# A change to a kernel

A Trainium2 kernel in raw Bass. Each change is traced through the code before it is run; then its result is given, and at the end why.

## The inputs

The reference program's inputs, by name, type and shape:

~~~text
L0_attn_x: float32 [8, 512, 128]
L0_attn_W_rvk: float32 [384, 128]
L0_attn_W_out: float32 [128, 128]
L0_attn_time_decay: float32 [128]
L0_attn_time_first: float32 [128]
L0_ffn_Win: float32 [128, 64]
L0_ffn_bin_: float32 [64]
L0_ffn_W1: float32 [64, 16]
L0_ffn_b1: float32 [64, 16]
L0_ffn_W2: float32 [64, 16]
L0_ffn_b2: float32 [64]
L0_ffn_Wout: float32 [64, 128]
L0_ffn_bout: float32 [128]
L0_c: float32 [8, 128]
L0_wmod: float32 [128, 768]
L1_attn_W_Q: float32 [128, 128]
L1_attn_W_K: float32 [128, 128]
L1_attn_W_V: float32 [128, 128]
L1_attn_W_O: float32 [128, 128]
L1_ffn_w_g: float32 [8, 128]
L1_ffn_c_fc: float32 [8, 128, 512]
L1_ffn_c_proj: float32 [8, 512, 128]
L1_c: float32 [8, 128]
L1_wmod: float32 [128, 768]
L2_attn_W_in: float32 [128, 128]
L2_attn_b_in: float32 [128]
L2_attn_W_qkva: float32 [2048, 128]
L2_attn_b_qkva: float32 [2048]
L2_attn_W_y: float32 [128, 512]
L2_attn_b_y: float32 [128]
L2_attn_W_out: float32 [128, 128]
L2_attn_b_out: float32 [128]
L2_attn_h0_re: float32 [8, 32, 32]
L2_attn_h0_im: float32 [8, 32, 32]
L2_ffn_gate_w: float32 [2, 128]
L2_ffn_w1: float32 [2, 128, 512]
L2_ffn_b1: float32 [2, 512]
L2_ffn_w2: float32 [2, 512, 128]
L2_ffn_b2: float32 [2, 128]
L2_ffn_sw1: float32 [128, 512]
L2_ffn_sb1: float32 [512]
L2_ffn_sw2: float32 [512, 128]
L2_ffn_sb2: float32 [128]
L2_c: float32 [8, 128]
L2_wmod: float32 [128, 768]
L3_attn_Wq: float32 [128, 1024]
L3_attn_Wk: float32 [128, 1024]
L3_attn_Wv: float32 [128, 256]
L3_attn_Wa: float32 [128, 8]
L3_attn_Wb: float32 [128, 8]
L3_attn_Wg: float32 [128, 256]
L3_attn_Wo: float32 [256, 128]
L3_attn_A_log: float32 [8]
L3_attn_dt_bias: float32 [8]
L3_attn_conv_q: float32 [1024, 4]
L3_attn_conv_k: float32 [1024, 4]
L3_attn_conv_v: float32 [256, 4]
L3_attn_o_norm_w: float32 [32]
L3_ffn_W_r: float32 [128, 128]
L3_ffn_W_k: float32 [128, 128]
L3_ffn_W_v: float32 [128, 128]
L3_ffn_mu_r: float32 [128]
L3_ffn_mu_k: float32 [128]
L3_c: float32 [8, 128]
L3_wmod: float32 [128, 768]
~~~

## The kernel

This version passes the check below. Parts that the changes do not touch are left out, as marked.

~~~python
from contextlib import ExitStack
import numpy as np
import concourse.bass as bass
from concourse import mybir
F32 = mybir.dt.float32
U32 = mybir.dt.uint32
ALU = mybir.AluOpType
ACT = mybir.ActivationFunctionType
AX = mybir.AxisListType
C = 128
B = 8
T = 512
# ... lines 13 to 18 left out
    def __init__(self, steps, stage, counts, unit=1):
        self.steps, self.stage, self.counts, self.unit, self.n = steps, stage, counts, unit, 0
# ... lines 21 to 25 left out
    def at(self, name):
        return self.counts.get((self.stage, self.steps.name, name), 1)
# ... lines 28 to 30 left out
        self.ps = self.stack.enter_context(nc.psum_tensor("ps", [128, 8, 512], F32))
# ... lines 32 to 85 left out
def place(k, a, names, stack):
    for name in names:
        k.w[name] = k.sb("w_" + name, list(a[name].shape), a[name].dtype, stack)
def load(k, a, group, stack):
    place(k, a, GROUPS[group], stack)
# ... lines 91 to 98 left out
def load_weights(k, a):
    nc = k.nc
    place(k, a, GROUPS["all"], k.stack)
# ... lines 102 to 107 left out
    place(k, a, GROUPS["modulation"], scope)
# ... lines 109 to 183 left out
def layer0(k, q1, k1, v1, qbar, kbar):
    nc = k.nc
    with ExitStack() as s:
# ... lines 187 to 194 left out
        P = [k.ps[:, i, :] for i in range(8)]
# ... lines 196 to 696 left out
        bank = lambda l, i: k.ps[:, 2 * l + i, :]
# ... lines 698 to 833 left out
def experts(k, h1, gate_rows, h_rows, batches):
# ... lines 835 to 837 left out
    with ExitStack() as s:
# ... lines 839 to 844 left out
        with nc.Block() as block:
# ... lines 846 to 888 left out
            def _(e):
                def up(n):
# ... lines 891 to 906 left out
                up(0)
                for n in range(N):
                    if n + 1 < N:
                        up(n + 1)
                    down(n)
        k.end()
R, I = 1, 2
KI, KR = 0, 1
LOG_MIN = -19.0
def gla(k, a, gate_rows, h_rows):
    nc = k.nc
    with ExitStack() as s:
# ... lines 919 to 942 left out
        S, S2 = sb("S", [C, 2, 4, 2, 32]), sb("S2", [C, 256])
        y = sb("y", [C, 2, 2, T])
        P = [k.ps[:, i, :] for i in range(8)]
# ... lines 946 to 962 left out
        ORDER = (("copy", 0), ("keys", 0), ("scores", (0, 0)), ("turn", "decays"), ("scores", (0, 1)), ("scores", (0, 2)), ("scores", (0, 3)), ("gains", 0),
                 ("make", "center"), ("root", 0), ("up", 0), ("down", -4), ("sums", 0), ("states", 0), ("make", "spread"), ("up", 1), ("down", -3),
                 ("up", 2), ("down", -2), ("make", "normed"),
                 ("scores", (1, 0)), ("outputs", (0, 0)), ("up", 3), ("turn", "run0"), ("scores", (1, 1)), ("outputs", (0, 1)), ("down", -1),
                 ("scores", (1, 2)), ("outputs", (0, 2)), ("scores", (1, 3)), ("outputs", (0, 3)), ("outputs", (0, 4)), ("turn", "run1"), ("turn", "values"),
                 ("gains", 1), ("root", 1), ("up", 4), ("down", 0), ("sums", 1), ("states", 1), ("make", "hidden"), ("up", 5), ("down", 1), ("make", "gate"),
                 ("scores", (2, 0)), ("outputs", (1, 0)), ("up", 6), ("turn", "blocks"), ("scores", (2, 1)), ("outputs", (1, 1)), ("down", 2),
                 ("scores", (2, 2)), ("outputs", (1, 2)), ("make", "gated"), ("scores", (2, 3)), ("outputs", (1, 3)), ("outputs", (1, 4)), ("gains", 2),
                 ("root", 2), ("up", 7), ("down", 3), ("sums", 2), ("states", 2), ("make", "decay"), ("up", 8), ("down", 4), ("turn", "carry"), ("up", 9),
                 ("down", 5),
                 ("scores", (3, 0)), ("outputs", (2, 0)), ("make", "query"), ("scores", (3, 1)), ("outputs", (2, 1)), ("up", 10), ("down", 6),
                 ("turn", "turned"), ("scores", (3, 2)), ("outputs", (2, 2)), ("make", "key"), ("scores", (3, 3)), ("outputs", (2, 3)), ("outputs", (2, 4)),
                 ("gains", 3), ("up", 11), ("down", 7), ("make", "units"), ("sums", 3), ("states", 3), ("root", 3), ("turn", "split"), ("up", 12),
                 ("down", 8), ("outputs", (3, 0)), ("outputs", (3, 1)), ("outputs", (3, 2)), ("outputs", (3, 3)), ("outputs", (3, 4)), ("out", "hidden"),
                 ("up", 13), ("down", 9), ("out", "gate"), ("up", 14), ("down", 10), ("turn", "negate"), ("up", 15), ("down", 11), ("make", "logs"),
                 ("out", "gated"), ("out", "last"), ("down", 12), ("down", 13), ("down", 14), ("down", 15), ("residual", 0))
        MLP = ("root", "up", "down", "residual")
# ... lines 980 to 991 left out
        def units():
# ... lines 993 to 1006 left out
            with nc.Block() as block:
# ... lines 1008 to 1044 left out
                def _(e):
# ... lines 1046 to 1055 left out
                    def scores(which):
# ... lines 1057 to 1065 left out
                        for part, j, n_ in ((part, j, n_) for part in range(2) for j in range(4) for n_ in range(3)):
                            h4 = (turn_ + n_ // 2) % 4
                            t, r_ = slice(i * C + 32 * j, i * C + 32 * j + 32), ts(h4, 32)
                            keys_, planes = (K[n_][r_, KR, t], slice(1, 3)) if part == 0 else (K[n_][r_, KI, t], slice(0, 2))
                            col = 64 * h4 + (256 if n_ == 1 else 0)
                            scored = P[n_ // 2][ts(j, 32), col:col + 64].rearrange("p (r x) -> p r x", r=2)
                            ins = e.matmul(later(scored, n_), keys_, queries(n_, planes, r_, 4 * i + j),
                                           start=(turn_ == 0 and part == 0 and n_ != 1), stop=(part == 1),
                                           tile_position=(32 * h4, 32 * j), skip_group_check=True)
                        ins.then_inc(pe.steps, pe.did(now(f"s{i}{turn_}")))
                    def gains(i):
# ... lines 1077 to 1080 left out
                        for j in range(4):
# ... lines 1082 to 1085 left out
                            for part, h4 in ((part, h4) for part in range(2) for h4 in range(4)):
                                ins = e.matmul(P[1][ts(h4, 32), 256 + j * 64:320 + j * 64], KT[rows, (KR, KI)[part], i, ts(h4, 32)],
                                               V[rows, i, 4 * c["sg"] + h4, (slice(32, 96), slice(0, 64))[part]], start=(part == 0), stop=(part == 1),
                                               tile_position=(32 * j, 32 * h4))
                        ins.then_inc(pe.steps, pe.did(now(f"g{i}")))
                    def outputs(which):
# ... lines 1092 to 1101 left out
                        if turn_ < 4:
                            for part, second, bank in ((part, second, bank) for part in range(2) for second in range(2) for bank in range(2)):
                                j, h4 = (turn_ + bank) % 4, 2 * bank + second
                                rows, t = ts(j, 32), slice(i * C + 32 * j, i * C + 32 * j + 32)
                                ins = e.matmul(P[4 + bank][ts(second, 64), t], V[rows, i, 4 * c["sg"] + h4, (slice(32, 96), slice(0, 64))[part]],
                                               S[rows, i % 2, h4, part, :], start=(turn_ == 0 and part == 0), stop=False,
                                               tile_position=(32 * j, 64 * second), skip_group_check=True)
                        else:
                            for j, part, h4 in ((j, part, h4) for j in range(4) for part in range(2) for h4 in (0, 2, 1, 3)):
                                t = slice(i * C + 32 * j, i * C + 32 * j + 32)
                                ins = e.matmul(P[4 + h4 // 2][ts(h4 % 2, 64), t], H(4 * i + j, c["sg"])[ts(h4, 32), (slice(32, 96), slice(0, 64))[part]],
                                               qs(c["sg"])[ts(h4, 32), part, t], start=False, stop=(part == 1),
# ... lines 1114 to 1165 left out
                    def up(i):
# ... lines 1167 to 1189 left out
                    in_turn(keys=keys, scores=scores, gains=gains, outputs=outputs, turn=turn, make=make, out=out, up=up, down=down)
                @block.scalar
                def _(e):
# ... lines 1193 to 1284 left out
                    def up(i):
# ... lines 1286 to 1291 left out
                    in_turn(copy=copy, keys=keys, make=make, turn=turn, out=out, up=up)
# ... lines 1293 to 1492 left out
def routed_mlp(k, batches):
    nc = k.nc
    with ExitStack() as s:
# ... lines 1496 to 1501 left out
        P = [k.ps[:, i, :] for i in range(8)]
# ... lines 1503 to 1607 left out
def delta_rule(k):
    nc = k.nc
    TAPS, NH, NT = 4, 8, 4
    with ExitStack() as s:
# ... lines 1612 to 1627 left out
        S = k.sb("d_S", [C, NH, 32], stack=s)
# ... lines 1629 to 1632 left out
        F, X, W = (k.sb("d_" + n, [C, 2, 4, 32], stack=s) for n in ("F", "X", "W"))
        rv, zz, ze, o1 = (k.sb("d_" + n, [C, 2, 4, 32], stack=s) for n in ("r", "zz", "ze", "o1"))
        P = [k.ps[:, i, :] for i in range(8)]
        q = small
        mlp_h, mlp_t, masked = k.sb("m_h2", [C, T], stack=s), k.sb("m_t2", [C, T], stack=s), k.sb("m_masked2", [C, T], stack=s)
        rect = k.sb("m_r2", [C, 2, T // 2], stack=s)
        dw, gate_w, bias = k.sb("m_dw2", [C, 1], stack=s), k.sb("m_gate2", [C, C], stack=s), k.sb("m_bias2", [C, 1], stack=s)
        FIRST, GROUPS = 2, [(p_, half, pair) for p_ in (2, 0, 1) for half in range(2) for pair in range(2)]
        pe, act, dve, pool, dma = k.stage("delta_start")
        with nc.Block() as block:
            @block.scalar
            def _(e):
                e.activation(neg_a[:], k.w["A_log"][:], ACT.Exp).then_inc(act.steps, act.did("a"))
            @block.vector
            def _(e):
                e.memset(hp2[:, :, 0:3], 0.0).then_inc(dve.steps, dve.did())
                for j in range(TAPS):
                    e.tensor_tensor(w_v[:, j], k.w["Wv3"][:], k.w["conv_v"][:, j], ALU.mult).then_inc(dve.steps, dve.did())
                e.tensor_tensor(dw[:], k.w["gate_w2"][:, 1:2], k.w["gate_w2"][:, 0:1], ALU.subtract).then_inc(dve.steps, dve.did())
                e.wait_ge(dve.steps, dve.n)
                e.tensor_copy(gate_w[:], dw[:, 0:1].to_broadcast([C, C])).then_inc(dve.steps, dve.did())
                e.tensor_reduce(bias[:], k.w["b2_2"][:], AX.X, ALU.add).then_inc(dve.steps, dve.did())
                e.wait_ge(act.steps, act.at("a"))
                e.tensor_scalar(neg_a[:], neg_a[:], -1.0, None, ALU.mult).then_inc(dve.steps, dve.did())
        k.end()
        f2 = lambda ap: ap.rearrange("p h t -> p (h t)")
        v4 = lambda ap: ap.rearrange("p (h t) -> p h t", h=4)
        inv, mk, few = v4(P[0][:, 0:128]), P[1], P[3]
        bank = lambda i: P[2]
        squares = lambda x: sq[:, x % 4]
        INVERT = [("x", 0)] + [(step, l) for l in range(1, 4) for step in "fx"] + [("f", 4), ("y", 4)]
        SOLVE = [("state", 0), ("solve", 0)] + [(step, j) for j in range(1, 4) for step in ("before", "solve")] + [("finish", 0)]
        MAKE = {0: 0, 3: 1, 6: 2}
        NI = len(INVERT)
        NU, TU = 2 * B, NT * NI
        def pieces_at():
            at = {}
            def put(u, turn, *piece, place=2):
                at.setdefault((TU * u + turn, place), []).append((u,) + piece)
            for turn in range(-6 * NI, NU * TU, NI):
                put(0, turn - 1, "table", 0)
            for u in range(NU):
                if u % 2 == 0:
                    for turn, x in ((-55, 1), (-54, 2), (-52, 3)):
                        put(u, turn, "norm", x)
                for turn, piece in ((-36, ("small", 0)), (-35, ("gate", 0)), (-33, ("gate", 1)), (-30, ("gate", 2)), (-24, ("gate", 3)), (-24, ("gate", 4))):
                    put(u, turn, *piece)
                for x in range(5):
                    put(u, x - 9, "norms", x)
                for x in range(32):
                    turn = NI * (x // 8) - 50 + x % 8
                    if x % 8 == 0:
                        put(u, turn - 1, "taps", x)
                    elif x % 8 == 4:
                        put(u, turn, "taps", x)
                for x in range(8):
                    for j in range(TAPS):
                        put(u, NI * (x // 2) - (50, 45)[x % 2] + (0, 0, 1, (3, 2)[x % 2])[j], "conv", TAPS * x + j, place=(1 if j == 0 else 2))
                for x in range(8):
                    put(u, NI * (x // 2) - 46 + 4 * (x % 2), "taps_done", x, place=(1 if x % 2 == 0 else 2))
                    put(u, NI * (x // 2) - 42 + 2 * (x % 2), "squares", x)
                for x in range(NT):
                    put(u, NI * x - 14, "values", x)
                    put(u, NI * x - 13, "values_done", x)
                    put(u, NI * x - 3, "scale", x)
                put(u, 16, "weigh", 0)
                for x in range(NT - 1):
                    put(u, NI * x - 11, "keys", x)
                    put(u, NI * x - 10, "keys_done", x)
                for turn, x in ((9, 0), (11, 1), (12, 2), (13, 3)):
                    put(u, TU + turn, "rms", x)
                if u % 2:
                    for turn, x in ((14, 0), (15, 1), (16, 2)):
                        put(u, TU + turn, "out", x)
            for b in range(FIRST, B):
                for w in range(2 + 1 + len(GROUPS)):
                    turn = TU * 2 * (b - FIRST) + 12 + NI * (w // 2) + (2, 6)[w % 2]
                    if w == 0:
                        steps = ((0, 1, "center"), (0, 2, "square"))
                    elif w == 1:
                        steps = ((0, 1, "mean"), (1, 1, "root"), (2, 2, "normed"), (4, 2, "h"))
# ... lines 1714 to 1720 stand in the diff
                        put(0, turn + later, "mlp", (b, w, step), place=place)
            return at
        def mlp_reads(dve, act, u, run):
            n = 4 * u + run // 2 - 8 + run % 2
            b, w = FIRST + n // 8, 2 * (n % 8) + 1 - run % 2
            if n < 0 or b >= B or w >= 3 + len(GROUPS):
                return None
            return (act, act.at(f"m{b}copy")) if w == 0 else (act, act.at(f"m{b}ln")) if w == 1 else (dve, dve.at(f"m{b}mask0" if w == 2 else f"m{b}part{w}"))
        def run_before(b, w):
            n = 8 * (b - FIRST) + 6 + w // 2 + w % 2
            return f"u{n // 4}conv{TAPS * (2 * (n % 4) + 1 - w % 2) + 3}"
        def all_units(name):
            st = pe, act, dve, pool, dma = k.stage(name)
            tmp = OT
            at = pieces_at()
            chunk = lambda u, i: f"u{u}c{i}"
            def in_turn(make, invert, solve, prepare):
                first, last = min(at)[0], max(at)[0]
                for turn in range(first, max(last, NU * TU + len(SOLVE)) + 1):
                    u, i, step = turn // TU, turn % TU // NI, turn % NI
                    for piece in at.get((turn, 0), ()):
                        prepare(*piece)
                    if turn >= 0 and step < len(SOLVE) and 0 < turn // NI <= NU * NT:
                        n = turn // NI - 1
                        solve(n // NT, n % NT, *SOLVE[step])
                    n = turn // NI + 1
                    if step in MAKE and 0 <= n < NU * NT:
                        make(n // NT, n % NT, MAKE[step])
                    for piece in at.get((turn, 1), ()):
                        prepare(*piece)
                    if 0 <= turn < NU * TU:
                        invert(u, i, *INVERT[step])
                    for piece in at.get((turn, 2), ()):
                        prepare(*piece)
            ring, order = {}, []
            def note(u, what, x):
                if what == "norm" and x < 3 or what in ("small", "values", "keys", "out") or (what, x) == ("gate", 2):
                    ring[u, what, x] = len(order)
                    order.append((u, what, x))
            in_turn(lambda *a: None, lambda *a: None, lambda *a: None, note)
            ring_bank = lambda u, what, x: P[6 + ring[u, what, x] % 2]
            tap_bank = lambda run: P[4 + run % 2]
            def emptied(e, u, what, x):
                n = ring[u, what, x] - 2
                if n < 0:
                    return
                v, was, y = order[n]
                on_dve = {("norm", 1): "nh", ("small", 0): "abread", ("gate", 2): "gc", ("out", 2): "x"}
                if (was, y) in on_dve:
                    e.wait_ge(dve.steps, dve.at(f"u{v}" + on_dve[was, y]))
                else:
                    done = {"values": f"values{y}", "keys": f"keys{y}", "out": f"oT{y}", "norm": "nln"}[was]
                    e.wait_ge(act.steps, act.at(f"u{v}{done}"))
            with nc.Block() as block:
                @block.tensor
                def _(e):
                    def make(u, c, part):
                        n, g, t = chunk(u, c), u % 2, ts(c, C)
                        if part == 0:
                            if c == 0:
                                e.wait_ge(dve.steps, dve.at(f"u{u}g"))
                            if (u, c) > (0, 0):
                                e.wait_ge(dve.steps, dve.at("A" + (chunk(u, c - 1) if c else chunk(u - 1, 3))))
                            for h in range(4):
                                ins = e.matmul(mk[:, ts(h, C)], q["g"][:, c, 4 * g + h:4 * g + h + 1].to_broadcast([C, C]), k.w["upto3"][:], start=True, stop=True)
                            ins.then_inc(pe.steps, pe.did(f"gb{n}"))
                        else:
                            if c == 0 and part == 1:
                                e.wait_ge(act.steps, act.at(f"u{u}run7"))
                            e.wait_ge(dve.steps, dve.at((f"d{n}", f"P{n}")[part - 1]))
                            for h in range(4):
                                H = 4 * (u % 3) + h
                                ins = e.matmul(mk[:, ts(h, C)], QK[:, 1, H, t], QK[:, part - 1, H, t], start=True, stop=True)
                            ins.then_inc(pe.steps, pe.did((f"kq{n}", f"kk{n}")[part - 1]))
                    def products(stationary, moving):
                        for h in range(4):
                            for j in range(4):
                                rows = ts(j, 32)
                                ins = e.matmul(inv[rows, h], stationary[rows, h], moving[rows, h], start=True, stop=True, tile_position=(32 * j, 32 * j))
                        return ins
# ... lines 1801 to 1851 left out
                    def mlp(b, w, step):
                        place, bank_ = f"m{b}w{w}", P[5 - w % 2]
                        if w < 3 or step == "up0":
# ... lines 1855 to 1863 left out
                        elif step in ("up0", "up1"):
                            (p_, half, pair), j = GROUPS[w - 3], int(step[2])
                            if j:
                                e.wait_ge(act.steps, act.at(f"{place}relu0"))
# ... lines 1868 to 1872 left out
                            e.matmul(bank_[:, 0:256], k.w["w1_2"][:, p_, ts(2 * pair + j, C)], moving, start=True, stop=True,
                                     skip_group_check=True).then_inc(pe.steps, pe.did(place + step))
                        elif step in ("down0", "down1"):
                            (p_, half, pair), j = GROUPS[w - 3], int(step[4])
                            e.wait_ge(act.steps, act.at(f"{place}relu{j}"))
                            e.matmul(bank_[:, 256:512], k.w["w2_2"][:, p_, 2 * pair + j, :], rect[:, j], start=(j == 0), stop=(j == 1),
                                     skip_group_check=True).then_inc(pe.steps, pe.did(place + step))
# ... lines 1880 to 1941 left out
                            ins.then_inc(pe.steps, pe.did(f"{tag}keys{x}"))
                        elif what == "out":
                            emptied(e, u, "out", x)
                            b = ring_bank(u, "out", x)
                            if x < 2:
                                e.wait_ge(dve.steps, dve.at(tag + "normed"))
                                for i in range(NT):
                                    ins = e.transpose(b[:, ts(i, C)], O[:, i, ts(x, 4)].rearrange("p h x -> p (h x)"), k.w["ident"][:])
                                ins.then_inc(pe.steps, pe.did(f"{tag}oT{x}"))
                            else:
                                e.wait_ge(act.steps, act.at(f"{tag}oT1"))
                                for half in range(2):
                                    ins = e.matmul(b, k.w["Wo3"][:, half, :], OT[:, half], start=(half == 0), stop=(half == 1))
                                ins.then_inc(pe.steps, pe.did(tag + "att"))
                    in_turn(make, invert, solve, prepare)
                @block.gpsimd
                def _(e):
                    def make(u, c, part):
                        n, g = chunk(u, c), u % 2
                        a = (2 * c + g) % 4
                        if part == 0:
                            e.wait_ge(act.steps, act.at(f"d{n}"))
                            e.tensor_tensor(D[:, g], D[:, g], k.w["upto3"][:].unsqueeze(1).to_broadcast([C, 4, C]), ALU.mult).then_inc(pool.steps, pool.did(f"d{n}"))
                        elif part == 2:
                            e.wait_ge(act.steps, act.at(f"a{n}"))
                            for l, levels in enumerate((slice(0, 1), slice(1, 5))):
                                many = levels.stop - levels.start
                                e.tensor_tensor(M[:, a, levels], A32[:, a].unsqueeze(1).to_broadcast([C, many, 4, 32]),
                                                k.w["joins"][:, levels].unsqueeze(2).to_broadcast([C, many, 4, 32]), ALU.mult).then_inc(pool.steps, pool.did(f"c{l}{n}"))
                    def prepare(u, what, x):
                        tag, g = f"u{u}", u % 2
                        if what == "weigh":
                            own = ts(g, 4)
                            gate = G.rearrange("p i (h x) -> p i h x", h=NH)[:, :, own]
                            e.wait_ge(act.steps, act.at(tag + "values3"))
                            e.tensor_tensor(gate, gate, k.w["o_norm_w"][:].unsqueeze(1).unsqueeze(1).to_broadcast([C, NT, 4, 32]), ALU.mult).then_inc(pool.steps, pool.did(tag + "weighted"))
                        elif what == "rms" and x == 0:
                            og = O[:, :, ts(g, 4)]
                            o2 = D[:, g].rearrange("p h t -> p (h t)").rearrange("p (i h x) -> p i h x", i=NT, h=4)
                            e.wait_ge(dve.steps, dve.at("out" + chunk(u, NT - 1)))
                            e.tensor_tensor(o2, og, og, ALU.mult).then_inc(pool.steps, pool.did(tag + "o2"))
                        elif what == "taps_done":
                            if x >= 4:
                                e.wait_ge(pe.steps, pe.at(f"{tag}ss{x - 4}"))
                            elif u:
                                e.wait_ge(pe.steps, pe.at(f"u{u - 1}ss{x + 4}"))
                            e.wait_ge(act.steps, act.at(f"{tag}run{x}"))
                            qk = QK[:, x % 2, 4 * (u % 3) + x // 2]
                            e.tensor_tensor(squares(x), qk, qk, ALU.mult).then_inc(pool.steps, pool.did(f"{tag}sq{x}"))
                    in_turn(make, lambda *a: None, lambda *a: None, prepare)
                @block.scalar
                def _(e):
                    def make(u, c, part):
                        n, g = chunk(u, c), u % 2
                        if part == 0:
                            e.wait_ge(dve.steps, dve.at(f"d{n}"))
                            e.activation(D[:, g], D[:, g], ACT.Exp).then_inc(act.steps, act.did(f"d{n}"))
                        elif part == 2:
                            e.wait_ge(dve.steps, dve.at(f"A{n}"))
                            for j in range(4):
                                e.activation(A32[ts(j, 32), (2 * c + g) % 4], A[ts(j, 32), (2 * c + g) % 6, :, ts(j, 32)], ACT.Copy).then_inc(act.steps, act.did(f"a{n}"))
                    def invert(u, c, step, l):
                        n, g = chunk(u, c), u % 2
                        if step == "f":
                            e.wait_ge(pe.steps, pe.at(f"f{l}{n}"))
                            e.activation(F[:, g], inv, ACT.Copy).then_inc(act.steps, act.did(f"f{l}{n}"))
                    def mlp(b, w, step):
                        place, bank_ = f"m{b}w{w}", P[5 - w % 2]
                        if step == "square":
                            if b > FIRST:
                                e.wait_ge(pe.steps, pe.at(f"m{b - 1}w14down1"))
                                e.wait_ge(dve.steps, dve.at(f"m{b - 1}part14"))
                            e.wait_ge(pe.steps, pe.at(f"m{b}center"))
                            e.activation(mlp_t[:], bank_, ACT.Square).then_inc(act.steps, act.did(f"m{b}square"))
                            e.activation(mlp_h[:], bank_, ACT.Copy).then_inc(act.steps, act.did(f"m{b}copy"))
                        elif step == "root":
                            e.wait_ge(pe.steps, pe.at(f"m{b}mean"))
                            e.activation(mlp_t[:], bank_, ACT.Ln, bias=k.eps[:, 0:1]).then_inc(act.steps, act.did(f"m{b}ln"))
                            e.wait_ge(act.steps, act.at(f"m{b}ln"))
                            e.activation(mlp_t[:], mlp_t[:], ACT.Exp, scale=-0.5).then_inc(act.steps, act.did(f"m{b}root"))
                        elif step in ("relu0", "relu1"):
                            (p_, half, pair), j = GROUPS[w - 3], int(step[4])
                            f = 2 * pair + j
                            e.wait_ge(pe.steps, pe.at(f"{place}up{j}"))
                            e.activation(rect[:, j], bank_[:, 0:256], ACT.Relu, bias=k.w["b1_2"][:, p_, f:f + 1]).then_inc(act.steps, act.did(place + step))
                    def prepare(u, what, x):
                        tag, g = f"u{u}", u % 2
                        hs = ts(g, 4)
                        four = lambda n: q[n][:, :, hs]
                        if what == "mlp":
                            mlp(*x)
                        elif what == "norm" and x == 1:
                            e.wait_ge(pe.steps, pe.at(tag + "nc"))
                            e.activation(tmp[:, 0, :], ring_bank(u, "norm", 1), ACT.Square).then_inc(act.steps, act.did(tag + "nsq"))
                        elif what == "norm" and x == 2:
                            e.wait_ge(pe.steps, pe.at(tag + "nv"))
                            e.activation(tmp[:, 1, :], ring_bank(u, "norm", 2), ACT.Ln, bias=k.eps[:, 0:1]).then_inc(act.steps, act.did(tag + "nln"))
                            e.wait_ge(act.steps, act.at(tag + "nln"))
                            e.activation(tmp[:, 1, :], tmp[:, 1, :], ACT.Exp, scale=-0.5).then_inc(act.steps, act.did(tag + "nrs"))
                        elif what == "table":
                            e.preload_act_table_set(EXP_LN)
                        elif what == "values_done":
                            e.wait_ge(pe.steps, pe.at(f"{tag}values{x}"))
                            e.activation(VG[:, :, x, ts(g, 128)], ring_bank(u, "values", x)[:, 0:256].rearrange("p (v x) -> p v x", v=2),
                                         ACT.Silu).then_inc(act.steps, act.did(f"{tag}values{x}"))
                        elif what == "conv" and x % TAPS == 0:
                            run = x // TAPS
                            e.wait_ge(pe.steps, pe.at(f"{tag}run{run}"))
                            c = run % 2
                            if u or run > 1:
                                e.wait_ge(act.steps, act.at(f"{tag}run{run - 2}" if run > 1 else f"u{u - 1}run{6 + c}"))
                            e.activation(convolved[:, c], tap_bank(run), ACT.Copy, scale=k.w["conv_qk3"][:, c, 4 * g + run // 2, 3:4]).then_inc(act.steps, act.did(f"{tag}conv{x}"))
                        elif what == "taps_done":
                            e.wait_ge(dve.steps, dve.at(f"{tag}conv{TAPS * x + 3}"))
                            e.activation(QK[:, x % 2, 4 * (u % 3) + x // 2], convolved[:, x % 2], ACT.Silu).then_inc(act.steps, act.did(f"{tag}run{x}"))
                        elif what == "gate" and x == 0:
                            e.wait_ge(dve.steps, dve.at(tag + "negabs"))
                            e.activation(four("beta"), four("beta"), ACT.Exp, scale=-1.0).then_inc(act.steps, act.did())
                            e.activation(four("t"), four("t"), ACT.Exp).then_inc(act.steps, act.did())
                            e.wait_ge(act.steps, act.n)
                            e.activation(four("beta"), four("beta"), ACT.Ln, bias=1.0).then_inc(act.steps, act.did())
                            e.activation(four("sp"), four("t"), ACT.Ln, bias=1.0).then_inc(act.steps, act.did(tag + "sp"))
                            e.wait_ge(act.steps, act.n)
                            e.activation(four("beta"), four("beta"), ACT.Exp, scale=-1.0).then_inc(act.steps, act.did(tag + "beta"))
                        elif what == "gate" and x == 4:
                            e.wait_ge(dve.steps, dve.at(tag + "gc"))
                            e.activation(four("ga"), four("gc"), ACT.Exp).then_inc(act.steps, act.did())
                            e.activation(four("end"), four("end"), ACT.Exp).then_inc(act.steps, act.did())
                            e.activation(four("gtot"), four("gtot"), ACT.Exp).then_inc(act.steps, act.did(tag + "ga"))
                        elif what == "norms" and x == 3:
                            e.wait_ge(dve.steps, dve.at(tag + "ssq"))
                            e.activation(ssq[:, :, :, hs], ssq[:, :, :, hs], ACT.Ln).then_inc(act.steps, act.did())
                            e.wait_ge(act.steps, act.n)
                            e.activation(four("qn"), ssq[:, 0, :, hs], ACT.Exp, scale=-0.5).then_inc(act.steps, act.did())
                            e.activation(four("n2"), ssq[:, 1, :, hs], ACT.Exp, scale=-1.0).then_inc(act.steps, act.did())
                            e.activation(four("kn"), ssq[:, 1, :, hs], ACT.Exp, scale=0.5).then_inc(act.steps, act.did(tag + "norms"))
                        elif what == "keys_done":
                            e.wait_ge(pe.steps, pe.at(f"{tag}keys{x}"))
                            e.activation(KT[:, x, hs].rearrange("p h x -> p (h x)"), ring_bank(u, "keys", x), ACT.Copy).then_inc(act.steps, act.did(f"{tag}keys{x}"))
                        elif what == "rms" and x == 2:
                            ms = q["ms"][:, :, hs]
                            e.wait_ge(dve.steps, dve.at(tag + "ms"))
                            e.activation(ms, ms, ACT.Ln).then_inc(act.steps, act.did())
                            e.wait_ge(act.steps, act.n)
                            e.activation(ms, ms, ACT.Exp, scale=-0.5).then_inc(act.steps, act.did(tag + "rms"))
                        elif what == "out" and x < 2:
                            e.wait_ge(pe.steps, pe.at(f"{tag}oT{x}"))
                            e.activation(OT[:, x], ring_bank(u, "out", x), ACT.Copy).then_inc(act.steps, act.did(f"{tag}oT{x}"))
                    e.preload_act_table_set(EXP_LN)
                    in_turn(make, invert, lambda *a: None, prepare)
                @block.vector
                def _(e):
                    wide = lambda name_, c, g, w: q[name_][:, c, 4 * g:4 * g + 4].unsqueeze(2).to_broadcast([C, 4, w])
                    eye32 = k.w["eye32"][:].unsqueeze(1).to_broadcast([C, 4, 32])
                    def make(u, c, part):
                        n, g = chunk(u, c), u % 2
                        a = (2 * c + g) % 6
                        if part == 0:
                            e.wait_ge(pe.steps, pe.at(f"gb{n}"))
                            if c == 0:
                                e.wait_ge(dve.steps, dve.at(f"u{u}gc"))
                            for h in range(4):
                                e.tensor_scalar(D[:, g, h], mk[:, ts(h, C)], q["gc"][:, c, 4 * g + h:4 * g + h + 1], 0.0,
                                                ALU.subtract, ALU.min).then_inc(dve.steps, dve.did(f"d{n}"))
                        elif part == 1:
                            e.wait_ge(pe.steps, pe.at(f"kq{n}"))
                            e.wait_ge(pool.steps, pool.at(f"d{n}"))
# ... lines 2109 to 2177 left out
                    def mlp(b, w, step):
                        place, bank_ = f"m{b}w{w}", P[5 - w % 2]
# ... lines 2180 to 2189 left out
                        elif step == "mask1":
                            e.wait_ge(pe.steps, pe.at(f"{place}up1"))
                            e.tensor_tensor(masked[:], mlp_h[:], masked[:], ALU.subtract).then_inc(dve.steps, dve.did(f"m{b}mask1"))
                        elif step == "part":
                            p_, half, pair = GROUPS[w - 3]
                            row, part = flat(k.X[:, b:b + 1, :])[:, ts(half, 256)], bank_[:, 256:512]
                            e.wait_ge(pe.steps, pe.at(f"{place}down1"))
                            if (p_, pair) == (2, 0):
                                with_bias = mlp_t[:, ts(half, 256)]
                                e.tensor_scalar(with_bias, part, bias[:, 0:1], None, ALU.add).then_inc(dve.steps, dve.did())
                                e.wait_ge(dve.steps, dve.n)
                                part = with_bias
                            elif w > 3:
                                e.wait_ge(dve.steps, dve.at(f"m{b}part{w - 1}"))
                            e.scalar_tensor_tensor(row, part, of(GB), row, ALU.mult, ALU.add).then_inc(dve.steps, dve.did(f"m{b}part{w}"))
                    def prepare(u, what, x):
# ... lines 2206 to 2208 left out
                        if what == "mlp":
                            if x[2] in ("normed", "h", "mask0", "mask1", "part"):
# ... lines 2211 to 2290 left out
def channel_mix(k):
    nc = k.nc
    with ExitStack() as s:
# ... lines 2294 to 2296 left out
        P = [k.ps[:, i, :] for i in range(8)]
# ... lines 2298 to 2547 left out
~~~

## The check

Each version is built for the chip and then run in the instruction-level simulator with its race detector on. The run must end, and the outputs must be finite and agree with the reference within bounds. A version can fail by a data race, a semaphore race, a deadlock, NaN or inf, wrong values, a read of memory that it has not written, or a refusal by the build. The simulator fills memory that was never written with NaN and refuses most reads of bytes that still belong to an earlier tile.

## Change 1, to the kernel above

~~~diff
--- before.py
+++ after.py
@@ -1714,7 +1714,7 @@
                     elif w == 2:
                         steps = ((0, 1, "score"), (0, 2, "mask0"))
                     else:
-                        steps = ((0, 1, "up0"), (0, 2, "relu0"), (1, 1, "down0"), (1, 1, "up1"), (1, 2, "relu1"), (2, 1, "down1"), (2, 2, "part"))
+                        steps = ((0, 1, "up0"), (0, 2, "relu0"), (1, 1, "up1"), (1, 1, "down0"), (1, 2, "relu1"), (2, 1, "down1"), (2, 2, "part"))
                     if w == 10:
                         steps += ((2, 2, "mask1"),)
                     for later, place, step in steps:
~~~

### Trace

1. The single hunk edits the step tuple of `pieces_at` for MLP parts with `w >= 3`. In turn `later=1`, place 1, `("up1")` now comes before `("down0")`. Offsets, places and the other five steps stay. Touched are the bank `P[5 - w % 2]`, whose columns 0:256 belong to up and 256:512 to down, and the order of counts on `pe.steps`. No tile, shape or operand is new.

2. Does the list order reach the tensor queue? `put` appends with `at.setdefault(...).append(...)`, and `in_turn` runs `for piece in at.get((turn, 1), ()): prepare(*piece)`. Both pieces have the same key, so PE now issues up0, up1, down0, down1 instead of up0, down0, up1, down1. For b=2, w=3 the base turn is `12 + NI*1 + 6`; up0 falls there, up1 and down0 one turn later, and down1 two turns later.

3. Can up1 overwrite what relu0 still reads? Up1 writes `bank_[:, 0:256]`, the columns relu0 reads. Its printed `if j: e.wait_ge(act.steps, act.at(f"{place}relu0"))` comes before the matmul. The wait sits inside up1's own branch and moves with it, so this closes.

4. Does down0 have its input? It waits for `relu{j}` with j=0 and reads `rect[:, 0]`. Relu1 writes `rect[:, 1]`, so even an early relu1 leaves that input intact. Down1 waits relu1 and reads `rect[:, 1]`. This closes.

5. Do the semaphore counts survive? With a local count of n just before the pair, the old values were down0 = n+1 and up1 = n+2; now up1 = n+1 and down0 = n+2. Waits name the step, as in `pe.at(f"{place}up1")`, and are looked up by name in `counts`. The code filling that table is left out, but nothing printed ties a name to its old number. The effect of the lookup is that relu1's wait now ends one PE increment before down0.

6. Can the swap deadlock? Up1 and down0 both need relu0, which needs up0, already issued. Relu1 needs up1; down1 needs relu1. No edge points backward.

7. Do the written bits suffer? Up1 has `start=True`; down0 has `start=True`; down1 has `start=False`. In the Trainium skill's PSUM page, a first matmul clears the bits of the whole 2 KiB bank over the written quadrants. In the new order, down0's clear follows up1, which never accumulates again, and no start lies between down0 and down1. Down1 therefore adds to down0, as intended. The old order has up1's start between them, which that rule would make lossy; the stated pass of that version does not explain how its check tolerated this. The new order is no worse here.

8. Who touches the bank while down0 runs? ScalarE's relu1 does `e.wait_ge(pe.steps, pe.at(f"{place}up{j}"))` with j=1, then reads `bank_[:, 0:256]`. Down0 writes `bank_[:, 256:512]` of the same bank on all 128 partitions. In the old order down0 preceded up1, and the skill's TensorE page states that matmuls start and complete in program order, so up1's increment proved down0 finished.

9. Is that protection replaced? For w=3, the bank is `P[4]`. Up1 completes and increments to n+1; relu1 may begin reading P[4]. Down0 is next on PE, and its only printed wait, relu0, was already satisfied before up1. It thus writes P[4] with no edge to relu1 in either direction. Columns 0:256 and 256:512 are different bytes, but the PSUM page says a TensorE write and a ScalarE read of one bank and quadrant collide even at disjoint columns. The same happens with P[5] at w=4 and in the final w=14.

10. Are there further readers? For w=10, `mask1` waits up1 but reads SBUF `mlp_h` and `masked`, and its place is unchanged. `part` reads `bank_[:, 256:512]` after down1, which follows down0 in PE order. Both close against this swap. The parts not printed add no instruction between up1 and down0 on the tensor queue.

11. Weighing: arithmetic, counts and progress hold, and accumulation is sound. The surviving fault is step 9: each part now leaves relu1's read and down0's write of one bank unordered. The missing edge is independent of schedule, and the two instructions become ready together, so a PSUM bank conflict is the first failure to expect. The remaining doubt is whether the detector judges by bank or only by bytes. The forecast is a data race.

Verdict before the run: it fails with a data race (chance of passing: 24 in 100).

### Result

The version failed with a data race.

~~~text
PsumBankConflict: PSUM bank conflict (core 0): Activation READ(ps) and the earlier PE WRITE(ps) both use PSUM bank 5, partitions 0-31, and nothing orders them: the earlier instruction is PE instruction #15892 and engine Activation is only synchronized with PE instructions through #15891.
Prior Instruction I-31215 :  PE Matmult wait:S[scalar_steps]>=120 out=[dt.float32@ps_set+2816:[[4096, 128], [1, 256]]] in=[dt.float32@m_r2_set:[[512, 128], [1, 256]], dt.float32@w_w2_2_set+1280:[[1536, 128], [1, 128]]] start_tensor_calc=True stop_tensor_calc=False tile_size=(128, 128) tile_position=(0, 0)  update:S[tensor_steps]++1
Current Instruction I-47108 : ACT Activation wait:S[tensor_steps]>=134 out=[dt.float32@m_r2_set+256:[[512, 128], [1, 256]]] in=[dt.float32@ps_set+2560:[[4096, 128], [1, 256]], dt.float32@w_b1_2_set+11:[[12, 128], [1, 1]], 1, 0] func=ActivationFunctionType.Relu  update:S[scalar_steps]++1
~~~

## Trying a fix

Step 9 found this. PE #15892 is `down0`, writing `ps_set+2816` in bank 5; Activation is `relu1`, reading `ps_set+2560` and synchronized only through #15891, `up1`. `relu1` must wait for `down0`; the swapped order can stay, and each part is covered.

~~~diff
--- before.py
+++ after.py
@@ -2023,5 +2023,5 @@
                             (p_, half, pair), j = GROUPS[w - 3], int(step[4])
                             f = 2 * pair + j
-                            e.wait_ge(pe.steps, pe.at(f"{place}up{j}"))
+                            e.wait_ge(pe.steps, pe.at(place + ("up0", "down0")[j]))
                             e.activation(rect[:, j], bank_[:, 0:256], ACT.Relu, bias=k.w["b1_2"][:, p_, f:f + 1]).then_inc(act.steps, act.did(place + step))
                     def prepare(u, what, x):
~~~

`down0` follows `up1` on the tensor queue, so its count covers both writes before `relu1` reads the bank. `down0` needs only `relu0`, issued earlier on ScalarE, so no cycle arises; `down1` still waits for `relu1`. The names already exist in the count table and no count is added. The remaining risk is a hidden dependence of left-out lines on the old order, or a values fault masked by the race; both look small. Chance of passing: 91 in 100.

The patched version passed the check.

The run confirms that `relu1` waiting for `down0` orders the two uses of the bank; the patched version was not run on a chip. It cures the fault and keeps `up1` ahead of `down0`. It gives up `relu1` starting as soon as `up1` is done, which the shared bank does not allow where nothing else orders `down0`. No other printed place needs mending. For odd w, step 1 of the inversion very likely gave the order already.

## Why change 1 failed

The deciding rule is the PSUM page's in the Trainium skill: a TensorE write and a ScalarE read in one bank and quadrant collide, even at disjoint columns. Before the change, `down0` was issued ahead of `up1`, so the wait on `up1` covered both. By that rule a chip could be harmed too, where the two accesses overlap in time; this was not run.

The trace in hindsight. Steps 8 and 9 decided it.

Step 9's "with no edge to relu1 in either direction" is very likely false for its example, w=3. With NI=9, `relu1` falls at turn 28, and 28 % 9 = 1 is the step ("f", 1), where ACT's `invert` first waits for PE's `f1`. PE very likely issues that after `down0`; its `invert` body is not printed. The right example is P[5] at w=4: turn 33 is step 6, where ACT's `invert` does nothing.

Step 11's "each part now leaves relu1's read and down0's write of one bank unordered" is too wide for the same reason: it is sure of six of the twelve parts, the even w from 4 to 14.

Step 10's claim about unprinted parts was a guess; the adjacent numbers #15891 and #15892 support it. The result settles step 11's doubt: the detector judges by bank. Step 7's doubt about the old order's accumulation stays open. The patched version passed in the new order, which has no start between `down0` and `down1`.

To carry over. When matmuls sharing a PSUM bank are reordered, check each other-engine wait on one of them: it covers the matmuls issued before its target, not those now behind it. Then check by turn whether another wait on that engine, or a wait of the later matmul for the reader, fills the gap.
